# Reordering the one-time buffer clears across the Pool, Scalar and Vector engines and splitting the start semaphore's thresholds

A Trainium2 kernel in raw Bass, reviewed for correctness before it was run.

## The reference

~~~python
import numpy as np
import jax
import jax.numpy as jnp
def _softmax(x, axis=-1):
    return jax.nn.softmax(x, axis=axis)
def _gelu(x):
    return jax.nn.gelu(x, approximate=True)
def _silu(x):
    return jax.nn.silu(x)
def _sigmoid(x):
    return jax.nn.sigmoid(x)
def _layernorm(x, axis=-1, eps=1e-05):
    m = jnp.mean(x, axis=axis, keepdims=True)
    v = jnp.var(x, axis=axis, keepdims=True)
    return (x - m) / jnp.sqrt(v + eps)
def _scatter_add(tgt, idx, src, axis=0):
    return tgt.at[idx].add(src)
def _segment_sum(src, seg, n):
    return jax.ops.segment_sum(src, seg, n)
kernel_name = 'mk_seq_postln_d1_jaxref_r8_4a6538'
def setup_inputs(seed: int=0):
    np.random.seed(seed)
    _w = jnp.asarray
    def _L0_attn_setup():
        import jax, jax.numpy as jnp
        import numpy as np
        D_MODEL = 128
        NUM_HEADS = 16
        HEAD_DIM = D_MODEL // NUM_HEADS
        MAX_SEQ_LEN = 256
        def _rope_tables(seq_len, head_dim):
            inv_freq = 1.0 / 10000.0 ** (jnp.arange(0, head_dim, 2, dtype=jnp.float32) / head_dim)
            pos = jnp.arange(seq_len, dtype=jnp.float32)
            freqs = jnp.einsum('i,j->ij', pos, inv_freq)
            return (jnp.cos(freqs), jnp.sin(freqs))
        def _apply_rope(x, cos_half, sin_half):
            x_even = x[..., ::2]
            x_odd = x[..., 1::2]
            rot_even = x_even * cos_half - x_odd * sin_half
            rot_odd = x_even * sin_half + x_odd * cos_half
            return jnp.stack([rot_even, rot_odd], axis=-1).reshape(x.shape)
        key = jax.random.key(seed)
        ks = jax.random.split(key, 9)
        B, S = (2, 256)
        glorot = lambda k: jax.random.normal(k, (D_MODEL, D_MODEL), dtype=jnp.float32) * (1.0 / np.sqrt(D_MODEL))
        return {'x': jax.random.normal(ks[0], (B, S, D_MODEL), dtype=jnp.float32), 'wq': glorot(ks[1]), 'bq': jnp.zeros((D_MODEL,), jnp.float32), 'wk': glorot(ks[2]), 'bk': jnp.zeros((D_MODEL,), jnp.float32), 'wv': glorot(ks[3]), 'bv': jnp.zeros((D_MODEL,), jnp.float32), 'wo': glorot(ks[4]), 'bo': jnp.zeros((D_MODEL,), jnp.float32)}
    _L0_attn_in = _L0_attn_setup()
    def _L0_ffn_setup():
        import jax, jax.numpy as jnp
        import numpy as np
        H = 128
        E = 8
        B, S = (4, 256)
        key = jax.random.key(seed)
        k1, k2, k3, k4 = jax.random.split(key, 4)
        x = jax.random.normal(k1, (B, S, H), dtype=jnp.float32)
        wg = jax.random.normal(k2, (H, E), dtype=jnp.float32) * 0.02
        W = jax.random.normal(k3, (E, H, H), dtype=jnp.float32) * 0.02
        b = jax.random.normal(k4, (E, H), dtype=jnp.float32) * 0.02
        return {'x': x, 'wg': wg, 'W': W, 'b': b}
    _L0_ffn_in = _L0_ffn_setup()
    _d = {'L0_attn_x': _L0_attn_in['x'], 'L0_attn_wq': _L0_attn_in['wq'], 'L0_attn_bq': _L0_attn_in['bq'], 'L0_attn_wk': _L0_attn_in['wk'], 'L0_attn_bk': _L0_attn_in['bk'], 'L0_attn_wv': _L0_attn_in['wv'], 'L0_attn_bv': _L0_attn_in['bv'], 'L0_attn_wo': _L0_attn_in['wo'], 'L0_attn_bo': _L0_attn_in['bo'], 'L0_ffn_wg': _L0_ffn_in['wg'], 'L0_ffn_W': _L0_ffn_in['W'], 'L0_ffn_b': _L0_ffn_in['b']}
    _x0 = _d['L0_attn_x']
    _d['L0_attn_x'] = jax.random.normal(jax.random.fold_in(jax.random.key(seed), 1), (16, 256, 128), dtype=_x0.dtype)
    del _x0
    return _d
def reference(L0_attn_x, L0_attn_wq, L0_attn_bq, L0_attn_wk, L0_attn_bk, L0_attn_wv, L0_attn_bv, L0_attn_wo, L0_attn_bo, L0_ffn_wg, L0_ffn_W, L0_ffn_b):
    def _L0_attn_ref(x, wq, bq, wk, bk, wv, bv, wo, bo):
        import jax, jax.numpy as jnp
        import numpy as np
        D_MODEL = 128
        NUM_HEADS = 16
        HEAD_DIM = D_MODEL // NUM_HEADS
        MAX_SEQ_LEN = 256
        def _rope_tables(seq_len, head_dim):
            inv_freq = 1.0 / 10000.0 ** (jnp.arange(0, head_dim, 2, dtype=jnp.float32) / head_dim)
            pos = jnp.arange(seq_len, dtype=jnp.float32)
            freqs = jnp.einsum('i,j->ij', pos, inv_freq)
            return (jnp.cos(freqs), jnp.sin(freqs))
        def _apply_rope(x, cos_half, sin_half):
            x_even = x[..., ::2]
            x_odd = x[..., 1::2]
            rot_even = x_even * cos_half - x_odd * sin_half
            rot_odd = x_even * sin_half + x_odd * cos_half
            return jnp.stack([rot_even, rot_odd], axis=-1).reshape(x.shape)
        B, S, _ = x.shape
        q = (x @ wq + bq).reshape(B, S, NUM_HEADS, HEAD_DIM)
        k = (x @ wk + bk).reshape(B, S, NUM_HEADS, HEAD_DIM)
        v = (x @ wv + bv).reshape(B, S, NUM_HEADS, HEAD_DIM)
        cos, sin = _rope_tables(S, HEAD_DIM)
        cos = cos[None, :, None, :]
        sin = sin[None, :, None, :]
        q = _apply_rope(q, cos, sin)
        k = _apply_rope(k, cos, sin)
        q = q.transpose(0, 2, 1, 3)
        k = k.transpose(0, 2, 1, 3)
        v = v.transpose(0, 2, 1, 3)
        scores = jnp.einsum('bhqd,bhkd->bhqk', q, k) / jnp.sqrt(jnp.float32(HEAD_DIM))
        causal = jnp.where(jnp.tril(jnp.ones((S, S), jnp.float32)) == 0, -1000000000.0, 0.0)
        scores = scores + causal
        attn = jax.nn.softmax(scores, axis=-1)
        out = jnp.einsum('bhqk,bhkd->bhqd', attn, v)
        out = out.transpose(0, 2, 1, 3).reshape(B, S, D_MODEL)
        return out @ wo + bo
    def _L0_ffn_ref(x, wg, W, b):
        import jax, jax.numpy as jnp
        import numpy as np
        H = 128
        E = 8
        B, S = (4, 256)
        Bb, Ss, Hh = x.shape
        Ee = wg.shape[1]
        T = Bb * Ss
        C = T // Ee
        xt = x.reshape(T, Hh)
        logits = xt @ wg
        probs = jax.nn.softmax(logits, axis=-1)
        idx = jnp.argmax(probs, axis=-1)
        mask = jax.nn.one_hot(idx, Ee, dtype=xt.dtype)
        locations = jnp.cumsum(mask, axis=0) - mask
        mask = mask * (locations < C).astype(xt.dtype)
        gate = jnp.sum(probs * mask, axis=-1)
        loc_s = jnp.sum(locations * mask, axis=-1).astype(jnp.int32)
        loc_oh = jax.nn.one_hot(loc_s, C, dtype=xt.dtype)
        dispatch = mask[:, :, None] * loc_oh[:, None, :]
        combine = gate[:, None, None] * dispatch
        exp_in = jnp.einsum('tec,th->ech', dispatch, xt)
        exp_out = jnp.einsum('ech,efh->ecf', exp_in, W) + b[:, None, :]
        out = jnp.einsum('tec,ecf->tf', combine, exp_out)
        return out.reshape(Bb, Ss, Hh)
    x = L0_attn_x
    x = _layernorm(x + _L0_attn_ref(x, L0_attn_wq, L0_attn_bq, L0_attn_wk, L0_attn_bk, L0_attn_wv, L0_attn_bv, L0_attn_wo, L0_attn_bo), axis=-1)
    x = _layernorm(x + _L0_ffn_ref(x, L0_ffn_wg, L0_ffn_W, L0_ffn_b), axis=-1)
    return x
_drawn_inputs = setup_inputs
def setup_inputs(seed=0):
    import zlib
    import numpy as np
    out = dict(_drawn_inputs(seed))
    spreads = {'L0_attn_bq': (0.0, 0.456),
     'L0_attn_bk': (0.0, 0.573),
     'L0_attn_bv': (0.0, 0.1),
     'L0_attn_bo': (0.0, 0.1)}
    factors = {'L0_ffn_b': 8.0}
    for name, (base, spread) in spreads.items():
        noise = np.random.default_rng([zlib.crc32(name.encode()), seed]).standard_normal(out[name].shape)
        drawn = base * np.exp(spread * noise) if base else spread * noise
        out[name] = jnp.asarray(drawn.astype(out[name].dtype))
    for name, factor in factors.items():
        out[name] = (out[name] * factor).astype(out[name].dtype)
    return out
~~~

## The kernel before

This version passed the check below.

Parts that the change does not touch are left out, as marked.

~~~python
import numpy as np
import concourse.bass as bass
from concourse import mybir
from contextlib import ExitStack
B, S, D = 16, 256, 128
H, HD = 16, 8
E = 8
TOK_TILES = S // 128
CAPACITY = B * S // E
GROUPS, GH = 4, 4
BLK = 32
NBLK = S // BLK
SCORE_ROWS = GH * 3 * HD
EPS = 1e-5
NEG = -3.0e9
BIG = float(2.0 ** 100)
SCALE = float(1.0 / np.sqrt(np.float32(HD)))
V_PITCH, V_ROW = 160, 640
V_WINDOW = [0, 96, 320, 416]
CHUNKS = [[(j, (2 * h, 2 * h + 1))] for j in range(4) for h in range(2)]
CHUNKS += [[(4, (0, 1, 2, 3))], [(5, (0, 1, 2, 3)), (7, (0, 1, 2, 3))], [(6, (0, 1, 2, 3))]]
NCH = len(CHUNKS)
B_SLOT, PV_SLOT, SLOTS = 2, 3, NCH + 3
EARLY = 1
CONSTS = {}
# ... lines 26 to 32 left out
NCONST = _layout()
# ... lines 34 to 44 left out
def layer_kernel(nc, x, wq, bq, wk, bk, wv, bv, wo, bo, wg, W, b, const, expert_rows, out):
    f32, fr, bf = mybir.dt.float32, mybir.dt.float32r, mybir.dt.bfloat16
    ALU, ACT, AX = mybir.AluOpType, mybir.ActivationFunctionType, mybir.AxisListType
# ... lines 48 to 50 left out
    plain = nc.dram_tensor("plain_parts", shape, f32, kind="Internal").ap()
    turned = nc.dram_tensor("turned_parts", shape, f32, kind="Internal").ap()
    with ExitStack() as ctx:
        def sb(name, shape, dt=f32):
            return ctx.enter_context(nc.sbuf_tensor(name, shape, dt))
        def pb(name, shape):
            return ctx.enter_context(nc.psum_tensor(name, shape, f32))
        def sem(name):
            return ctx.enter_context(nc.semaphore(name))
        cst = sb("cst", [128, NCONST])
        def C(name, rows=slice(0, 128)):
            at, w = CONSTS[name]
            return cst[rows, at:at + w]
        w_in = sb("w_in", [128, 5, 128])
        w_hi, w_lo = sb("w_hi", [128, 5, 128], fr), sb("w_lo", [128, 5, 128], fr)
        bias_rows = sb("bias_rows", [1, 6, 128])
        bias_cols = sb("bias_cols", [128, 5])
        bv_wide = sb("bv_wide", [128, 128])
        wo_in = sb("wo_in", [128, 128])
        out_bias = sb("out_bias", [128, 128])
        PR = 3
        probs = sb("probs", [128, PR, 512])
        w_exp = probs[:, 0:2, :].rearrange("p a (e f) -> p (a e) f", f=128)
        we_hi, we_lo = sb("we_hi", [128, E, 128], fr), sb("we_lo", [128, E, 128], fr)
        wg_in = sb("wg_in", [128, E])
        wg_parts = sb("wg_parts", [128, 2, E], fr)
        rot_cs = sb("rot_cs", [128, 2, 2, S])
        rot_c, rot_s = rot_cs[:, 0], rot_cs[:, 1]
        rows_in = sb("rows_in", [E, E * 128])
        b_row = sb("b_row", [1, E * 128])
        route_rows = sb("route_rows", [128, E * 128], fr)
        ident_bf, mask_a_bf, mask_b_bf = sb("ident_bf", [128, 128], bf), sb("mask_a_bf", [128, BLK], bf), sb("mask_b_bf", [128, BLK], bf)
        stacked_r = sb("stacked_r", [128, BLK], fr)
        before_bf, ones_bf = sb("before_bf", [128, 128], bf), sb("ones_bf", [128, 128], bf)
        zero, act_warm = sb("zero", [128, 1]), sb("act_warm", [128, 1])
        one, minus_half = sb("one", [1, 128]), sb("minus_half", [128, 2])
        x_in = sb("x_in", [128, 2, 128])
        xt_hi = [sb(f"xt_hi{p}", [128, S], fr) for p in range(2)]
        xt_lo = [sb(f"xt_lo{p}", [128, S], fr) for p in range(2)]
        rot = sb("rot", [128, 2, S])
        rot_hi, rot_lo = sb("rot_hi", [128, 2, S], fr), sb("rot_lo", [128, 2, S], fr)
        turn_hi, turn_lo = sb("turn_hi", [128, 2, S], fr), sb("turn_lo", [128, 2, S], fr)
        v_rows = sb("v_rows", [128, 2, 128])
        q_diag = [sb(f"q_diag{p}", [128, GROUPS, GH, S], fr) for p in range(2)]
        k_plain = [sb(f"k_plain{p}", [128, GROUPS, S], fr) for p in range(2)]
        row_max = sb("row_max", [128, NBLK, GROUPS])
        max_wide = sb("max_wide", [128, NBLK, H])
        max_parts = sb("max_parts", [128, NBLK, 2 * H], fr)
        max_rows = sb("max_rows", [32, S], fr)
        v_diag = [sb(f"v_diag{p}", [128, NBLK, V_ROW]) for p in range(2)]
        k_diag = [sb(f"k_diag{p}", [128, GROUPS, GH, S], fr) for p in range(2)]
        q_plain = [sb(f"q_plain{p}", [128, GROUPS, S], fr) for p in range(2)]
        weighted, sums = sb("weighted", [128, S]), sb("sums", [128, S])
        inv_den = sb("inv_den", [128, S])
        attn = sb("attn", [128, S])
        x_res, x_bias = sb("x_res", [128, 2, 128]), sb("x_bias", [128, 2, 128])
        z1, x1, z2 = sb("z1", [128, 2, 128]), sb("x1", [128, 2, 128]), sb("z2", [128, 2, 128])
        y_sel, y_out = sb("y_sel", [128, 2, 128]), sb("y_out", [128, 2, 128])
        st1, mv1, rs1 = sb("st1", [128, 2, 6]), sb("mv1", [128, 2, 2]), sb("rs1", [128, 2])
        st2, mv2, rs2 = sb("st2", [128, 2, 6]), sb("mv2", [128, 2, 2]), sb("rs2", [128, 2])
        x1t_hi, x1t_lo = sb("x1t_hi", [128, S], fr), sb("x1t_lo", [128, S], fr)
        logits = sb("logits", [128, 2, E])
        top, below, e_gate = sb("top", [128, 2]), sb("below", [128, 2, E]), sb("e_gate", [128, 2, E])
        e_sum, gate = sb("e_sum", [128, 2]), sb("gate", [128, 2])
        rank, first = sb("rank", [128, 2, E]), sb("first", [128, 2])
        chosen, chosen_f = sb("chosen", [128, 2, E], bf), sb("chosen_f", [128, 2, E])
        seen = sb("seen", [128, E], bf)
        kept, n_kept, gate_kept = sb("kept", [128, 2, E]), sb("n_kept", [128, 2]), sb("gate_kept", [128, 2])
        route = sb("route", [128, S], fr)
# ... lines 120 to 149 left out
        def diag_block(t, g, j):
            return t[:, g, :, :].rearrange("p h x -> p (h x)")[:, j:GH * S:NBLK]
        def is_step(s, first):
            return isinstance(s, int) and s == first
        def has(t):
# ... lines 155 to 165 left out
            with eng.Fori(0, (B - 4) // 2) as u:
                for k in range(2):
                    step(u * 2 + (3 + k), (3 + k) % 2, lambda o: u + (3 + k + o) // 2)
            for s in range(B - 1, B + 2):
                step(s, s % 2, lambda o: (s + o) // 2)
        W_LOADED, LATE_LOADED = 7 * 16, 5 * 16
        PARTS_WRITTEN = 6 * 16
        Q_HI, Q_LO, K_HI, K_LO = (0, 1), (2,), (1, 2), (0,)
        @block.sync
        def _(sp):
            sp.dma_start(cst[:, :], const).then_inc(s_["tables_loaded"], 16)
            sp.dma_start(x_in[:, :, :], of_seq(x_t, 0)).then_inc(s_["x_loaded"], 16)
            w = s_["w_loaded"]
            for i, a in ((0, wq), (2, wk), (4, wv)):
                sp.dma_start(w_in[:, i, :], a).then_inc(w, 16)
            for i, a in ((0, bq), (2, bk), (4, bv), (5, bo)):
                sp.dma_start(bias_rows[:, i, :], a.rearrange("(o n) -> o n", o=1)).then_inc(w, 16)
            w = s_["late_loaded"]
            sp.dma_start(w_exp[:, :, :], W.rearrange("e f h -> f e h")).then_inc(w, 16)
            sp.dma_start(wo_in[:, :], wo).then_inc(w, 16)
            sp.dma_start(wg_in[:, :], wg).then_inc(w, 16)
            sp.dma_start(b_row[:, :], b.rearrange("(o e) f -> o (e f)", o=1)).then_inc(w, 16)
            sp.dma_start(rows_in[:, :], expert_rows).then_inc(w, 16)
            def store(e):
                after(sp, "out_done", e, 1, 1)
                sp.nop(nofuse=True)
                sp.dma_start(of_seq(out_t, e), y_out[:, :, :]).then_inc(s_["stored"], 16)
            def step(s, p, half):
                a, b, c, d, e = s + 1, s, s - 1, s - 2, s - 3
                q = 1 - p
                if is_step(s, 0):
                    sp.wait_ge(s_["start_pool"], 3)
                if has(a) and not is_step(s, -1):
                    after(sp, "xt_ready", a)
                    sp.dma_start(x_in[:, :, :], of_seq(x_t, a)).then_inc(s_["x_loaded"], 16)
                if has(d):
                    after(sp, "xb_done", d)
                    sp.dma_start(x_res[:, :, :], of_seq(x_t, d)).then_inc(s_["res_loaded"], 16)
                if has(b):
                    after(sp, "pv_ready", b - 2, NCH, NCH)
                    after(sp, "b_parts_written", b, PARTS_WRITTEN, PARTS_WRITTEN)
                    sp.nop(nofuse=True)
                    kp, qp = of_seq(turned, b)[1], of_seq(plain, b)[0]
                    sp.dma_start(q_plain[p][0:SCORE_ROWS, :, :].bitcast(f32), qp.rearrange("g h t d x -> (h t d) g x"))\
                        .then_inc(s_[f"bops_loaded{p}"], 16)
                    for hl in range(GH):
                        sp.dma_start(k_diag[p][24 * hl:24 * hl + 24, :, hl, :].bitcast(f32),
                                     kp[:, hl].rearrange("g t d x -> (t d) g x")).then_inc(s_[f"bops_loaded{p}"], 16)
                if has(a):
                    def write(src, dst, qk, taus, name, done):
                        after(sp, done, a, 1, 1)
                        sp.nop(nofuse=True)
                        for tau in taus:
                            sp.dma_start(of_seq(dst, a)[qk, :, :, tau].rearrange("g h d x -> (g h) d x"),
                                         src[:, qk, :].bitcast(f32)).then_inc(s_[name], 16)
                    write(rot_hi, plain, 1, K_HI, "a_parts_written", "rothi_done")
                    write(turn_hi, turned, 0, Q_HI, "a_parts_written", "turnhi_done")
                    write(rot_lo, plain, 1, K_LO, "a_parts_written", "rotlo_done")
                    write(turn_lo, turned, 0, Q_LO, "a_parts_written", "turnlo_done")
                    write(rot_hi, plain, 0, Q_HI, "b_parts_written", "rothi_done")
                    write(rot_lo, plain, 0, Q_LO, "b_parts_written", "rotlo_done")
                    after(sp, "a_parts_written", a, PARTS_WRITTEN, PARTS_WRITTEN)
                    sp.nop(nofuse=True)
                    qp, kp = of_seq(turned, a)[0], of_seq(plain, a)[1]
                    if is_step(s, -1):
                        sp.wait_ge(s_["start_pool"], 1)
                    after(sp, "a_ready", a - 2, NCH, NCH)
                    sp.dma_start(k_plain[q][0:SCORE_ROWS, :, :].bitcast(f32), kp.rearrange("g h t d x -> (h t d) g x"))\
                        .then_inc(s_[f"aops_loaded{q}"], 16)
                    for hl in range(GH):
                        sp.dma_start(q_diag[q][24 * hl:24 * hl + 24, :, hl, :].bitcast(f32),
                                     qp[:, hl].rearrange("g t d x -> (t d) g x")).then_inc(s_[f"aops_loaded{q}"], 16)
                    if has(e):
                        store(e)
                    write(turn_hi, turned, 1, K_HI, "b_parts_written", "turnhi_done")
                    write(turn_lo, turned, 1, K_LO, "b_parts_written", "turnlo_done")
                elif has(e):
                    store(e)
            all_steps(sp, step)
            store(B - 1)
            sp.wait_ge(s_["stored"], 16 * B)
        @block.gpsimd
        def _(pool):
            def inverse_deviation(mv, rs, n, d):
                after(pool, f"mv{n}_done", d, 2, 2)
                pool.nop(nofuse=True)
                pool.tensor_scalar(rs[:, :], mv[:, :, 1], EPS, None, ALU.add).then_inc(s_[f"ve{n}_done"], 1)
                after(pool, f"ve{n}_done", d, 1, 1)
                pool.tensor_tensor(rs[:, :], rs[:, :], minus_half[:, :], ALU.pow).then_inc(s_[f"rs{n}_done"], 1)
            def output(e):
                inverse_deviation(mv2, rs2, 2, e)
                after(pool, "rs2_done", e, 1, 1)
                after(pool, "stored", e, 16)
                pool.nop(nofuse=True)
                for t in range(2):
                    last = pool.tensor_scalar(y_out[:, t, :], z2[:, t, :], mv2[:, t, 0:1], rs2[:, t:t + 1],
                                              ALU.subtract, ALU.mult)
                last.then_inc(s_["out_done"], 1)
            pool.memset(minus_half[:, :], -0.5)
            pool.memset(q_diag[0][:, :, :, :].bitcast(f32), 0.0)
            pool.memset(k_plain[0][:, :, :].bitcast(f32), 0.0).then_inc(s_["start_pool"], 1)
            pool.memset(route_rows[:, :].bitcast(f32), 0.0)
            def start_late():
                pool.memset(k_diag[0][:, :, :, :].bitcast(f32), 0.0)
                pool.memset(q_plain[0][:, :, :].bitcast(f32), 0.0).then_inc(s_["start_pool"], 1)
                pool.memset(k_diag[1][:, :, :, :].bitcast(f32), 0.0)
                pool.memset(q_plain[1][:, :, :].bitcast(f32), 0.0)
                pool.memset(q_diag[1][:, :, :, :].bitcast(f32), 0.0)
                pool.memset(k_plain[1][:, :, :].bitcast(f32), 0.0)
                pool.memset(seen[:, :], 0.0).then_inc(s_["start_pool"], 1)
            def step(s, p, half):
                a, b, c, d, e = s + 1, s, s - 1, s - 2, s - 3
                if has(d):
                    after(pool, "res_loaded", d, 16, 16)
                    after(pool, "z1_done", d)
                    if is_step(s, 2):
                        pool.wait_ge(s_["late_dve"], 4)
                    pool.tensor_tensor(x_bias[:, :, :], x_res[:, :, :],
                                       out_bias[:, :].unsqueeze(1).broadcast_to([128, 2, 128]), ALU.add)\
                        .then_inc(s_["xb_done"], 1)
                    inverse_deviation(mv1, rs1, 1, d)
                if has(a):
                    after(pool, "rothi_done", a, 1, 1)
                    parts_free(pool, a)
                    pool.tensor_tensor(rot_lo[:, :, :], rot[:, :, :], rot_hi[:, :, :].bitcast(f32), ALU.subtract)\
                        .then_inc(s_["rotlo_done"], 1)
                if is_step(s, -1):
                    start_late()
                if has(e):
                    output(e)
                if has(b):
                    after(pool, "vrows_done", b, 1, 1)
                    after(pool, "pv_ready", b - 2, NCH, NCH)
                    if has(e):
                        after(pool, "out_done", e, 1, 1)
                    elif has(a):
                        after(pool, "rotlo_done", a, 1, 1)
                    pool.nop(nofuse=True)
                    for jj in range(4):
                        for hl in range(GH):
                            dst = v_diag[p][BLK * hl:BLK * hl + BLK, jj:NBLK:4, :].rearrange("p t (g c) -> p t g c", c=V_PITCH)
                            src = v_rows[BLK * jj:BLK * jj + BLK, :, :].rearrange("p t (g c) -> p t g c", g=GROUPS)
                            last = pool.tensor_copy(dst[:, :, :, HD * hl:HD * hl + HD], src[:, :, :, HD * hl:HD * hl + HD])
                    last.then_inc(s_["v_done"], 1)
                    after(pool, "v_done", b, 1, 1)
                if has(d):
                    after(pool, "loc_ready", d, 1, 1)
                    for t in range(TOK_TILES):
                        pool.tensor_tensor(seen[:, :], seen[:, :], chosen[:, t, :], ALU.add).then_inc(s_["seen_done"], 1)
                        after(pool, "seen_done", d, 2, t + 1)
            all_steps(pool, step)
            output(B - 1)
        @block.scalar
        def _(act):
            def start_late():
                act.wait_ge(s_["start_dve"], 1)
                act.activation(v_diag[1][:, :, :], zero[:, :].unsqueeze(2).broadcast_to([128, NBLK, V_ROW]), ACT.Copy)\
                    .then_inc(s_["start_act"], 1)
                act.wait_ge(s_["tables_loaded"], 16)
                for p in range(2):
                    act.wait_ge(s_["start_pool"], 2 + p)
                    for g in range(GROUPS):
                        last = act.activation(
                            k_diag[p][SCORE_ROWS:128, g, :, :],
                            C("max_sel", slice(SCORE_ROWS, 128))[:, GH * g:GH * g + GH].unsqueeze(2).broadcast_to([32, GH, S]),
                            ACT.Copy)
                    last.then_inc(s_["start_act"], 1)
            act.wait_ge(s_["start_dve"], 1)
            act.activation(act_warm[:, :], zero[:, :], ACT.Copy)
            def step(s, p, half):
                a, b, c, d = s + 1, s, s - 1, s - 2
                q = 1 - p
                for slot in range(SLOTS):
                    k = slot - B_SLOT
                    if has(c) and 0 <= k < NCH:
                        n = columns_of(CHUNKS[k])
                        after(act, "b_ready", c, NCH, k + 1)
                        after(act, "pv_ready", c, NCH, k + 1 - PR)
                        act.activation(probs[:, k % PR, 0:n], ps_b[k % 2][:, 0:n], ACT.Exp, scale=SCALE)\
                            .then_inc(s_["exp_done"], 1)
                    if slot == 1 and has(a):
                        after(act, "xt_ready", a, 1, 1)
                        after(act, "v_ready", a - 2, 1, 1)
                        act.activation(xt_hi[q][:, :], ps_m[:, 1, 0:S], ACT.Copy).then_inc(s_["xh_done"], 1)
                    if slot == 7 and has(d):
                        after(act, "x1t_ready", d, 1, 1)
                        act.activation(x1t_hi[:, :], ps_n[:, 0:S], ACT.Copy).then_inc(s_["x1h_done"], 1)
                    if slot == 8 and has(b):
                        after(act, "v_ready", b, 1, 1)
                        after(act, "v_done", b)
                        act.activation(v_rows[:, :, :], ps_m[:, 0, 0:256].rearrange("p (t c) -> p t c", t=2), ACT.Copy)\
                            .then_inc(s_["vrows_done"], 1)
                    if slot == 5 and has(a):
                        after(act, "rot_done", a, 1, 1)
                        parts_free(act, a)
                        act.activation(rot_hi[:, :, :], rot[:, :, :], ACT.Copy).then_inc(s_["rothi_done"], 1)
                        act.activation(turn_hi[:, :, :].rearrange("p i (r j) -> p i j r", j=NBLK),
                                       rot[:, :, :].rearrange("p i (j r) -> p i j r", j=NBLK), ACT.Copy)\
                            .then_inc(s_["turnhi_done"], 1)
                    if slot == 6 and has(a):
                        after(act, "rotlo_done", a, 1, 1)
                        act.activation(turn_lo[:, :, :].rearrange("p i (r j) -> p i j r", j=NBLK),
                                       rot_lo[:, :, :].bitcast(f32).rearrange("p i (j r) -> p i j r", j=NBLK), ACT.Copy)\
                            .then_inc(s_["turnlo_done"], 1)
                    if slot == 6 and is_step(s, -1):
                        start_late()
                    if slot == 11 and has(b):
                        after(act, "ex_ready", b, 1, 1)
                        after(act, "maxrows_loaded", b, 16)
                        for i in range(4):
                            last = act.activation(max_rows[:, :].rearrange("m (i2 i r) -> m i i2 r", i2=2, i=4)[:, i],
                                                  ps_n[32 * i:32 * i + 32, 0:2 * BLK].rearrange("m (i2 r) -> m i2 r", i2=2),
                                                  ACT.Copy)
                        last.then_inc(s_["maxrows_done"], 1)
                        after(act, "maxrows_done", b, 1, 1)
                        after(act, "pv_ready", b - 2, NCH, NCH)
                        act.dma_start(q_plain[p][SCORE_ROWS:128, :, :].bitcast(f32),
                                      max_rows[:, :].bitcast(f32).unsqueeze(1).broadcast_to([32, GROUPS, S]))\
                            .then_inc(s_["maxrows_loaded"], 16)
                    if slot == 13 and has(c):
                        after(act, "pv_ready", c, NCH, NCH)
                        after(act, "normed", c)
                        for to, at, done in ((sums, 32, "sums_copied"), (weighted, 0, "pv_copied")):
                            for g in range(GROUPS):
                                rows = 64 * (g % 2) + at
                                last = act.activation(to[32 * g:32 * g + 32, :], ps_pv[rows:rows + 32, g // 2, :], ACT.Copy)
                            last.then_inc(s_[done], 1)
                    if slot == 10 and has(d):
                        after(act, "below_done", d, 1, 1)
                        act.activation(e_gate[:, :, :], below[:, :, :], ACT.Exp).then_inc(s_["egate_done"], 1)
            all_steps(act, step)
        @block.vector
        def _(dve):
            dve.memset(zero[:, :], 0.0).then_inc(s_["start_dve"], 1)
            dve.memset(one[:, :], 1.0)
            dve.wait_ge(s_["w_loaded"], W_LOADED)
            for i in (0, 2):
                for t, rows in ((w_in, 128), (bias_rows, 1)):
                    src, dst = (t[0:rows, i + o, :].rearrange("p (m two) -> p m two", two=2) for o in (0, 1))
                    dve.tensor_scalar(dst[:, :, 0], src[:, :, 1], -1.0, None, ALU.mult)
                    last = dve.tensor_copy(dst[:, :, 1], src[:, :, 0])
            last.then_inc(s_["swapped"], 1)
            dve.wait_ge(s_["swapped"], 1)
            dve.tensor_copy(w_hi[:, :, :], w_in[:, :, :]).then_inc(s_["w_split"], 1)
            dve.wait_ge(s_["w_split"], 1)
            dve.tensor_tensor(w_lo[:, :, :], w_in[:, :, :], w_hi[:, :, :].bitcast(f32), ALU.subtract)\
                .then_inc(s_["w_split"], 1)
            dve.wait_ge(s_["bias_ps"], 1)
            dve.tensor_copy(bias_cols[:, :], ps_n[:, 0:5]).then_inc(s_["bias_done"], 1)
            dve.wait_ge(s_["bias_done"], 1)
            def start_late():
                dve.tensor_copy(bv_wide[:, :], bias_cols[:, 4:5].broadcast_to([128, 128])).then_inc(s_["late_dve"], 1)
                dve.tensor_copy(ident_bf[:, :], C("ident"))
                dve.tensor_copy(mask_a_bf[:, :], C("mask_a"))
                dve.tensor_copy(mask_b_bf[:, :], C("mask_b"))
                dve.tensor_copy(stacked_r[:, :], C("stacked"))
                dve.tensor_copy(before_bf[:, :], C("before"))
                dve.memset(ones_bf[:, :], 1.0)
                dve.memset(route[:, :].bitcast(f32), 1.0)
                dve.memset(v_diag[0][:, :, :], 0.0).then_inc(s_["start_dve"], 1)
                dve.wait_ge(s_["late_pe"], 1)
                turned_w = ps_m[:, :, :].rearrange("p a (e f) -> p (a e) f", e=4)
                dve.tensor_copy(we_hi[:, :, :], turned_w).then_inc(s_["late_dve"], 1)
                dve.wait_ge(s_["late_dve"], 2)
                dve.tensor_tensor(we_lo[:, :, :], turned_w, we_hi[:, :, :].bitcast(f32), ALU.subtract)\
                    .then_inc(s_["late_dve"], 1)
                dve.wait_ge(s_["late_pe"], 2)
                dve.tensor_copy(out_bias[:, :], ps_n[:, 0:128]).then_inc(s_["late_dve"], 1)
                dve.wait_ge(s_["late_loaded"], LATE_LOADED)
                dve.tensor_copy(wg_parts[:, 0, :], wg_in[:, :])
                dve.wait_ge(s_["start_pool"], 2)
                dve.tensor_copy(route_rows[0:E, :], rows_in[:, :])
                dve.tensor_copy(route_rows[32:33, :], b_row[:, :]).then_inc(s_["late_dve"], 1)
                dve.wait_ge(s_["late_dve"], 5)
                dve.tensor_tensor(route_rows[64:65, :], b_row[:, :], route_rows[32:33, :].bitcast(f32), ALU.subtract)
                dve.tensor_tensor(wg_parts[:, 1, :], wg_in[:, :], wg_parts[:, 0, :].bitcast(f32), ALU.subtract)\
                    .then_inc(s_["late_dve"], 1)
                dve.wait_ge(s_["start_dve"], 2)
                dve.wait_ge(s_["start_act"], 1)
                for p in range(2):
                    for g in range(GROUPS):
                        last = dve.tensor_copy(v_diag[p][:, :, V_PITCH * g + 32:V_PITCH * g + 64],
                                               C("head_cols")[:, 0:32].unsqueeze(1).broadcast_to([128, NBLK, 32]))
                last.then_inc(s_["late_dve"], 1)
            def norm_stats(z, st, mv, n, d):
                for t in range(2):
                    dve.bn_stats(st[:, t, :], z[:, t, :]).then_inc(s_[f"st{n}_done"], 1)
                for t in range(2):
                    after(dve, f"st{n}_done", d, 2, t + 1)
                    dve.nop(nofuse=True)
# ... lines 456 to 465 left out
            def step(s, p, half):
                a, b, c, d, e = s + 1, s, s - 1, s - 2, s - 3
                q = 1 - p
                for slot in range(SLOTS):
                    t, k = maxima_at(slot, a, b)
                    if t is not None:
# ... lines 472 to 475 left out
                        for j, gs in CHUNKS[k]:
                            n = len(gs) * width(j)
                            last = dve.tensor_reduce(row_max[:, NBLK - 1 - j, gs[0]:gs[-1] + 1],
                                                     ps_a[k % 2][:, col:col + n].rearrange("p (g x) -> p g x", g=len(gs)),
                                                     AX.X, ALU.max)
# ... lines 481 to 496 left out
                    if slot == 3 and has(a):
# ... lines 498 to 509 left out
                        dve.tensor_tensor(rot[:, :, :], rot_c[:, :, :], rot_s[:, :, :], ALU.add).then_inc(s_["rot_done"], 1)
                    if slot == 4 and is_step(s, -1):
                        start_late()
                    if slot == 4 and has(d):
# ... lines 514 to 530 left out
                    if slot == 9 and has(d):
# ... lines 532 to 536 left out
                        after(dve, "top_done", d, 1, 1)
                        dve.tensor_tensor(below[:, :, :], logits[:, :, :], top[:, :].unsqueeze(2).broadcast_to([128, 2, E]),
                                          ALU.subtract).then_inc(s_["below_done"], 1)
                        after(dve, "below_done", d, 1, 1)
                        dve.scalar_tensor_tensor(out=rank[:, :, :], in0=below[:, :, :], scalar=0.0,
                                                 in1=C("tie").unsqueeze(1).broadcast_to([128, 2, E]),
                                                 op0=ALU.is_ge, op1=ALU.mult).then_inc(s_["rank_done"], 1)
                        after(dve, "rank_done", d, 1, 1)
                        dve.tensor_reduce(first[:, :], rank[:, :, :], AX.X, ALU.max).then_inc(s_["first_done"], 1)
                        after(dve, "first_done", d, 1, 1)
                        after(dve, "seen_done", d, 2)
                        dve.tensor_tensor(chosen[:, :, :], rank[:, :, :], first[:, :].unsqueeze(2).broadcast_to([128, 2, E]),
                                          ALU.is_equal)
                        dve.tensor_tensor(chosen_f[:, :, :], rank[:, :, :], first[:, :].unsqueeze(2).broadcast_to([128, 2, E]),
                                          ALU.is_equal).then_inc(s_["chosen_done"], 1)
                    if slot == 10 and has(b):
                        after(dve, "a_taken", b, NCH, NCH)
                        dve.tensor_tensor(max_wide[:, :, :].rearrange("p i (g h) -> p (i g) h", g=GROUPS),
                                          row_max[:, :, :].rearrange("p i g -> p (i g)").unsqueeze(2).broadcast_to([128, NBLK * GROUPS, GH]),
                                          C("head_is").unsqueeze(1).broadcast_to([128, NBLK * GROUPS, GH]), ALU.mult)\
                            .then_inc(s_["widened"], 1)
                        after(dve, "widened", b, 1, 1)
# ... lines 559 to 585 left out
        def _(pe):
# ... lines 587 to 606 left out
            def masks(dst, chunk, rows, at_end):
                col = 0
                for j, gs in chunk:
                    n = len(gs) * width(j)
                    v = dst[:, col:col + n].rearrange("p (g x) -> p g x", g=len(gs))
                    v = v[:, :, width(j) - BLK:width(j)] if at_end else v[:, :, 0:BLK]
                    mm = pe.matmul(v, ident_bf[:, :], rows[:, :].unsqueeze(1).broadcast_to([128, len(gs), BLK]),
                                   start=False, stop=True, skip_group_check=True)
                    col += n
                return mm
            def step(s, p, half):
                a, b, c, d = s + 1, s, s - 1, s - 2
                q = 1 - p
                for slot in range(SLOTS):
                    k = slot - B_SLOT
                    if has(c) and 0 <= k < NCH:
                        if k == 0:
                            after(pe, f"bops_loaded{q}", half(-1), 80, 80)
                            if is_step(s, 1):
                                pe.wait_ge(s_["start_act"], 3)
                            after(pe, "maxrows_loaded", c, 16, 16)
                        after(pe, "exp_done", c, NCH, k - 1)
                        for i, (j, g, col) in enumerate(parts_of(CHUNKS[k])):
                            pe.matmul(ps_b[k % 2][:, col:col + width(j)], diag_block(k_diag[q], g, j),
                                      q_plain[q][:, g, BLK * j:S], start=(i == 0), stop=False, skip_group_check=True)
                        masks(ps_b[k % 2], CHUNKS[k], mask_b_bf, False).then_inc(s_["b_ready"], 1)
                    t, k = maxima_at(slot, a, b)
                    if t is not None:
# ... lines 635 to 638 left out
                        for i, (j, g, col) in enumerate(parts_of(CHUNKS[k])):
                            pe.matmul(ps_a[k % 2][:, col:col + width(j)], diag_block(q_diag[at], g, NBLK - 1 - j),
                                      k_plain[at][:, g, 0:width(j)], start=(i == 0), stop=False, skip_group_check=True)
                        masks(ps_a[k % 2], CHUNKS[k], mask_a_bf, True).then_inc(s_["a_ready"], 1)
                    k = slot - PV_SLOT
                    if has(c) and 0 <= k < NCH:
# ... lines 645 to 648 left out
                        for j, g, col in parts_of(CHUNKS[k]):
                            mm = pe.matmul(ps_pv[:, g // 2, BLK * j:S], v_diag[q][:, j, V_WINDOW[g]:V_WINDOW[g] + 128],
                                           probs[:, k % PR, col:col + width(j)], start=(j == 0 and g == 0),
                                           stop=(k == NCH - 1), skip_group_check=True)
# ... lines 653 to 660 left out
                    if slot == 2 and has(a):
                        after(pe, "xl_done", a, 1, 1)
                        if is_step(s, -1):
                            pe.wait_ge(s_["w_split"], 2)
                        for i in range(2):
# ... lines 666 to 668 left out
                        mm.then_inc(s_["qk_ready"], 1)
                    if slot == 4 and is_step(s, -1):
                        start_late()
                    if slot == 4 and has(d):
# ... lines 673 to 697 left out
                    if slot == 11 and has(b):
                        after(pe, "parted", b, 2, 2)
                        if has(d):
                            after(pe, "logits_done", d, 1, 1)
                        for i in range(NBLK // 4):
                            mm = pe.matmul(ps_n[:, BLK * i:BLK * i + BLK],
                                           max_parts[:, 4 * i:4 * i + 4, :].rearrange("p i m -> p (i m)"), stacked_r[:, :],
                                           start=(i == 0), stop=True, skip_group_check=True)
                        mm.then_inc(s_["ex_ready"], 1)
                    if slot == 11 and has(d):
# ... lines 708 to 710 left out
                        for t in range(2):
                            terms = [(before_bf, chosen[:, t, :]), (ones_bf, seen[:, :])] + [(ones_bf, chosen[:, 0, :])] * t
                            for i, (l, r) in enumerate(terms):
                                pe.matmul(ps_loc[:, t, :], l[:, :], r, start=(t == 0 and i == 0), stop=(i == len(terms) - 1),
# ... lines 715 to 759 left out
_INS = ['L0_attn_x', 'L0_attn_wq', 'L0_attn_bq', 'L0_attn_wk', 'L0_attn_bk', 'L0_attn_wv', 'L0_attn_bv', 'L0_attn_wo',
        'L0_attn_bo', 'L0_ffn_wg', 'L0_ffn_W', 'L0_ffn_b']
def kernel(**inputs):
# ... lines 763 to 773 left out
    for name, a in arrays.items():
        args.append(nc.dram_tensor(name, a.shape, _mybir.dt.from_np(a.dtype), kind="ExternalInput").ap())
    args.append(nc.dram_tensor("out_0_dram", (B, S, D), _mybir.dt.float32, kind="ExternalOutput").ap())
# ... lines 777 to 780 left out
~~~

## The change

The change moves the one-time clears earlier and lets each consumer wait only for the clears it needs. Pool clears the set-0 operands before the first step. It then clears the set-1 A operands, followed by `seen` and the set-1 B operands, so `start_pool` now counts to 4 instead of 3. The Scalar engine's throwaway warm-up activation is replaced by the real clear of `v_diag[1]`, and the Vector engine clears `v_diag[0]` while it would otherwise wait for weights.

~~~diff
--- before.py
+++ after.py
@@ -81,9 +81,9 @@
         route_rows = sb("route_rows", [128, E * 128], fr)
         ident_bf, mask_a_bf, mask_b_bf = sb("ident_bf", [128, 128], bf), sb("mask_a_bf", [128, BLK], bf), sb("mask_b_bf", [128, BLK], bf)
         stacked_r = sb("stacked_r", [128, BLK], fr)
         before_bf, ones_bf = sb("before_bf", [128, 128], bf), sb("ones_bf", [128, 128], bf)
-        zero, act_warm = sb("zero", [128, 1]), sb("act_warm", [128, 1])
+        zero = sb("zero", [128, 1])
         one, minus_half = sb("one", [1, 128]), sb("minus_half", [128, 2])
         x_in = sb("x_in", [128, 2, 128])
         xt_hi = [sb(f"xt_hi{p}", [128, S], fr) for p in range(2)]
         xt_lo = [sb(f"xt_lo{p}", [128, S], fr) for p in range(2)]
@@ -192,17 +192,17 @@
                 sp.dma_start(of_seq(out_t, e), y_out[:, :, :]).then_inc(s_["stored"], 16)
             def step(s, p, half):
                 a, b, c, d, e = s + 1, s, s - 1, s - 2, s - 3
                 q = 1 - p
-                if is_step(s, 0):
-                    sp.wait_ge(s_["start_pool"], 3)
                 if has(a) and not is_step(s, -1):
                     after(sp, "xt_ready", a)
                     sp.dma_start(x_in[:, :, :], of_seq(x_t, a)).then_inc(s_["x_loaded"], 16)
                 if has(d):
                     after(sp, "xb_done", d)
                     sp.dma_start(x_res[:, :, :], of_seq(x_t, d)).then_inc(s_["res_loaded"], 16)
                 if has(b):
+                    if is_step(s, 0) or is_step(s, 1):
+                        sp.wait_ge(s_["start_pool"], 2 + 2 * b)
                     after(sp, "pv_ready", b - 2, NCH, NCH)
                     after(sp, "b_parts_written", b, PARTS_WRITTEN, PARTS_WRITTEN)
                     sp.nop(nofuse=True)
                     kp, qp = of_seq(turned, b)[1], of_seq(plain, b)[0]
@@ -226,10 +226,10 @@
                     write(rot_lo, plain, 0, Q_LO, "b_parts_written", "rotlo_done")
                     after(sp, "a_parts_written", a, PARTS_WRITTEN, PARTS_WRITTEN)
                     sp.nop(nofuse=True)
                     qp, kp = of_seq(turned, a)[0], of_seq(plain, a)[1]
-                    if is_step(s, -1):
-                        sp.wait_ge(s_["start_pool"], 1)
+                    if is_step(s, -1) or is_step(s, 0):
+                        sp.wait_ge(s_["start_pool"], 1 + 2 * a)
                     after(sp, "a_ready", a - 2, NCH, NCH)
                     sp.dma_start(k_plain[q][0:SCORE_ROWS, :, :].bitcast(f32), kp.rearrange("g h t d x -> (h t d) g x"))\
                         .then_inc(s_[f"aops_loaded{q}"], 16)
                     for hl in range(GH):
@@ -264,16 +264,16 @@
             pool.memset(minus_half[:, :], -0.5)
             pool.memset(q_diag[0][:, :, :, :].bitcast(f32), 0.0)
             pool.memset(k_plain[0][:, :, :].bitcast(f32), 0.0).then_inc(s_["start_pool"], 1)
             pool.memset(route_rows[:, :].bitcast(f32), 0.0)
+            pool.memset(k_diag[0][:, :, :, :].bitcast(f32), 0.0)
+            pool.memset(q_plain[0][:, :, :].bitcast(f32), 0.0).then_inc(s_["start_pool"], 1)
             def start_late():
-                pool.memset(k_diag[0][:, :, :, :].bitcast(f32), 0.0)
-                pool.memset(q_plain[0][:, :, :].bitcast(f32), 0.0).then_inc(s_["start_pool"], 1)
+                pool.memset(q_diag[1][:, :, :, :].bitcast(f32), 0.0)
+                pool.memset(k_plain[1][:, :, :].bitcast(f32), 0.0).then_inc(s_["start_pool"], 1)
+                pool.memset(seen[:, :], 0.0)
                 pool.memset(k_diag[1][:, :, :, :].bitcast(f32), 0.0)
-                pool.memset(q_plain[1][:, :, :].bitcast(f32), 0.0)
-                pool.memset(q_diag[1][:, :, :, :].bitcast(f32), 0.0)
-                pool.memset(k_plain[1][:, :, :].bitcast(f32), 0.0)
-                pool.memset(seen[:, :], 0.0).then_inc(s_["start_pool"], 1)
+                pool.memset(q_plain[1][:, :, :].bitcast(f32), 0.0).then_inc(s_["start_pool"], 1)
             def step(s, p, half):
                 a, b, c, d, e = s + 1, s, s - 1, s - 2, s - 3
                 if has(d):
                     after(pool, "res_loaded", d, 16, 16)
@@ -317,22 +317,20 @@
             output(B - 1)
         @block.scalar
         def _(act):
             def start_late():
-                act.wait_ge(s_["start_dve"], 1)
-                act.activation(v_diag[1][:, :, :], zero[:, :].unsqueeze(2).broadcast_to([128, NBLK, V_ROW]), ACT.Copy)\
-                    .then_inc(s_["start_act"], 1)
                 act.wait_ge(s_["tables_loaded"], 16)
                 for p in range(2):
-                    act.wait_ge(s_["start_pool"], 2 + p)
+                    act.wait_ge(s_["start_pool"], 2 + 2 * p)
                     for g in range(GROUPS):
                         last = act.activation(
                             k_diag[p][SCORE_ROWS:128, g, :, :],
                             C("max_sel", slice(SCORE_ROWS, 128))[:, GH * g:GH * g + GH].unsqueeze(2).broadcast_to([32, GH, S]),
                             ACT.Copy)
                     last.then_inc(s_["start_act"], 1)
             act.wait_ge(s_["start_dve"], 1)
-            act.activation(act_warm[:, :], zero[:, :], ACT.Copy)
+            act.activation(v_diag[1][:, :, :], zero[:, :].unsqueeze(2).broadcast_to([128, NBLK, V_ROW]), ACT.Copy)\
+                .then_inc(s_["start_act"], 1)
             def step(s, p, half):
                 a, b, c, d = s + 1, s, s - 1, s - 2
                 q = 1 - p
                 for slot in range(SLOTS):
@@ -397,8 +395,9 @@
         @block.vector
         def _(dve):
             dve.memset(zero[:, :], 0.0).then_inc(s_["start_dve"], 1)
             dve.memset(one[:, :], 1.0)
+            dve.memset(v_diag[0][:, :, :], 0.0).then_inc(s_["start_dve"], 1)
             dve.wait_ge(s_["w_loaded"], W_LOADED)
             for i in (0, 2):
                 for t, rows in ((w_in, 128), (bias_rows, 1)):
                     src, dst = (t[0:rows, i + o, :].rearrange("p (m two) -> p m two", two=2) for o in (0, 1))
@@ -421,9 +420,8 @@
                 dve.tensor_copy(stacked_r[:, :], C("stacked"))
                 dve.tensor_copy(before_bf[:, :], C("before"))
                 dve.memset(ones_bf[:, :], 1.0)
                 dve.memset(route[:, :].bitcast(f32), 1.0)
-                dve.memset(v_diag[0][:, :, :], 0.0).then_inc(s_["start_dve"], 1)
                 dve.wait_ge(s_["late_pe"], 1)
                 turned_w = ps_m[:, :, :].rearrange("p a (e f) -> p (a e) f", e=4)
                 dve.tensor_copy(we_hi[:, :, :], turned_w).then_inc(s_["late_dve"], 1)
                 dve.wait_ge(s_["late_dve"], 2)
~~~

## The check

The check is the build for the chip, then a run in the instruction-level simulator with its race detector on. The run must end, and the outputs must be finite and agree with the reference within bounds. The ways it can end:

A. it passes
B. a data race: two accesses to the same memory (SBUF, PSUM or DRAM) that nothing orders, a PSUM bank conflict among them
C. a semaphore race: a wait that different increments can meet, or an increment or clear that is not ordered with a wait and can change what the wait sees
D. deadlock or hang: instructions wait on each other for ever, whether the build finds the cycle, the simulator stops, or the run times out
E. NaN or inf turns up in an output or on the way
F. wrong values: finite, but they differ from the reference by more than the check allows
G. a read of memory that was never written or still holds another tile's data, or an access out of bounds
H. the build refuses the kernel: no space, an operand or instruction that the hardware rules do not allow, or a check of the builder such as low-precision accumulation
I. the chip stops the program with an error

## The review, before the run

**`start_pool` counts.** Pool increments it four times, in program order:
- 1 follows `q_diag[0]`, `k_plain[0]`.
- 2 follows `route_rows`, `k_diag[0]`, `q_plain[0]`.
- 3 follows `q_diag[1]`, `k_plain[1]`.
- 4 follows `seen`, `k_diag[1]`, `q_plain[1]`.

**SP waits.** In the A branch, `1 + 2 * a` gives 1 at s=-1 (a=0, q=0) and 3 at s=0 (a=1, q=1). These are the set-0 and set-1 A operands that the next DMAs write. In the B branch, `2 + 2 * b` gives 2 at s=0 (p=0) and 4 at s=1 (p=1), again matching. `is_step` is true only for Python integers, and the loop body starts at step 3, so no symbolic step reaches these waits. Dropping the wait for 3 at the top of step 0 frees the `x_in` load, which touches no cleared buffer, and lets the B loads at b=0 go after 2, which covers the set-0 buffers they write.

**Scalar waits.** `2 + 2 * p` gives 2 and 4, each after the matching `k_diag[p]` clear and before `max_sel` goes into rows 96 to 127. SP's DMA writes rows 0 to 95, so the two are disjoint. The Scalar queue's own DMA into `q_plain[p][SCORE_ROWS:128]` comes at b≥0, after Scalar has already waited for 4.

**Vector wait.** `dve.wait_ge(s_["start_pool"], 2)` guards `route_rows`. That clear still precedes the second increment.

**`seen`.** It no longer carries an increment of its own, but it precedes the fourth. PE reads it first at s=2, slot 11. At s=1 PE waits `start_act` 3, which Scalar gives only after `start_pool` 4. Pool's own later add waits `loc_ready`, which follows that PE work, so it is ordered too.

**`start_act`.** The order is unchanged: 1 for `v_diag[1]`, then 2 and 3 for the two `max_sel` writes. Vector waits 1 before writing the head columns, and PE waits 3.

**`v_diag[1]`.** Scalar reads `zero` after `start_dve` 1. Pool's first write into it, at b=1, follows `vrows_done`, a later Scalar instruction. Vector's head columns wait for `start_act` 1.

**`v_diag[0]`.** The clear moves earlier in the Vector stream, so any chain that followed its old position also follows the new one. Vector's same-engine overwrite still has `dve.wait_ge(s_["start_dve"], 2)`.

**Same semaphore, several increments.** Each start semaphore is raised by one engine in order, so a threshold names one increment.

**Deadlock.** Pool's early clears wait for nothing. Its `start_late` follows `rotlo_done` for a=0, and Scalar's slot 6 reads that before its own `start_late`. Scalar can therefore wait for 4 without blocking Pool. SP's writes at s=-1 need `turnlo_done`, also issued before Scalar's `start_late`. No cycle appears.

**Removed warm-up.** Nothing shown reads `act_warm`. The clear is a Copy too, and the Trainium skill's "ScalarE: Activation LUTs" lists copy among the functions in every table set. Values cannot change.

**Uninitialised reads and numerics.** Every buffer cleared before is still cleared over its full extent. No arithmetic changes, and SBUF use falls slightly.

**Least trust: `dve.memset(v_diag[0][:, :, :], 0.0).then_inc(s_["start_dve"], 1)`.** In its old place it followed the unsignalled copies of `ident_bf`, the masks, `stacked_r`, `before_bf`, and the memsets of `ones_bf` and `route`. `start_dve` 2 therefore used to imply that those were ready, and it no longer does. A PE wait on that value before its first `masks` call would now let PE read `ident_bf` too early.

The SP, Pool and Scalar blocks contain no such wait. The only shown wait for 2 is Vector's own, for the head columns. PE's prelude is not shown. A wait there on `late_dve` at 2 or above would still cover the copies, because `we_hi` follows them. The late weight transposes and the bias product already use `late_pe` and `late_dve` for hand-over, so that is the likelier link.

Chances: A 0.86, B 0.06, C 0.02, D 0.02, E 0.005, F 0.01, G 0.015, H 0.005, I 0.005.

Forecast: A.

## The result

The version passed the check.

## Which parts matter

Each of these was run through the same check:

- the change without its part at lines 196 to 205 (from `if is_step(s, 0):`) of the kernel before: passed the check
- the change without its part at lines 268 to 326 (from `def start_late():`) of the kernel before: failed with a data race ("RaceCondition: Single-core race (core 0) / WRITE(v_diag1) without proper synchronization with prior op WRITE(v_diag1) which is Activation instruction #6, but this WRITE is only synchronized with Activation instructions through #3. / Prior Instruction I-907 : ACT Activation wait:S[start_dve]>=1 out=[dt.float32@v_diag1_set:[[5120, 128], [1, 5120]]] in=[dt.float32@zero_set:[[1, 128], [0, 8], [0, 640]], 0, 1, 0] func=ActivationFunctionType.Copy  update:S[start_act]++1")
- the change without its part at lines 401 to 425 (from `dve.wait_ge(s_["w_loaded"], W_LOADED)`) of the kernel before: passed the check

## Why

The full change passed. What it moves is one-time setup, so the points to check are whether every consumer is still ordered after the clear it needs, and whether a threshold can now be met by a different increment.

**`start_pool`, thresholds against order.** Pool raises it four times:
- 1 after `q_diag[0]`, `k_plain[0]`
- 2 after `k_diag[0]`, `q_plain[0]`
- 3 after `q_diag[1]`, `k_plain[1]`
- 4 after `k_diag[1]`, `q_plain[1]`

Scalar's `act.wait_ge(s_["start_pool"], 2 + 2 * p)` gives 2 and 4, each after the clear of the matching `k_diag[p]`. The old `2 + p` would have given 3 for p=1. In the new Pool order that comes before the clear of `k_diag[1]`, so the `max_sel` write into rows 96 to 127 could meet the clear (not run).

**SP's loads into the cleared operands.** The new waits match the counts, but at s=0 and s=1 they are not the only order. Without the part at lines 196 to 205, the old wait for 3 at the top of step 0 is back and the B branch has no wait for 4 before the DMAs into `k_diag[1]` and `q_plain[1]`. That version passed, although 3 does not cover the clears of those two buffers.

A second chain explains it. At s=0, a=1, SP runs `write(rot_lo, plain, 1, K_LO, "a_parts_written", "rotlo_done")`. Pool issues the `rot_lo` for a=1 in its step 0, after `start_late()` in step -1. Having seen that `rotlo_done`, SP is behind all of Pool's clears. The same argument suggests that `1 + 2 * a` at s=0 is also covered, but leaving that wait out was not run.

**`v_diag[1]` and `start_act`.** This is the one place where a part left out failed, and the reason lies in what stayed. That part ends at line 326. Leaving it out restores Pool's old order and the old clear inside Scalar's `start_late`, and keeps the new clear that replaced `act_warm`. Scalar then clears `v_diag[1]` twice and raises `start_act` each time.

Vector's `dve.wait_ge(s_["start_act"], 1)` is met by the first clear, so the head-column copies may run against the second. At s=-1 Scalar's activations are the early clear, `xt_hi`, `rot_hi`, `turn_hi`, `turn_lo`, then the second clear. Counted from 1, that is the "Activation instruction #6" of the message.

"Only synchronized with Activation instructions through #3" fits Vector's `start_pool` wait for 2. In the restored order that increment follows Pool's `rot_lo`, which waited for `rothi_done`, number 3. The message does not name the writer's engine, so this is an inference from the counts.

In the real change there is one clear, one increment before the two `max_sel` increments, and threshold 1 means that clear. The failed run does not show that the old arrangement was wrong. It shows that the clear cannot stand in both places while Vector waits for `start_act` 1.

**`v_diag[0]`.** The version without the part at lines 401 to 425 keeps the clear in its late place and passed, and so did the early place. Either position is ordered. `dve.wait_ge(s_["start_dve"], 2)` still stands before the head columns. The early increment no longer implies that `ident_bf` and its neighbours are written, and the pass shows that nothing exercised in the run relied on that.

**No cycle.** Scalar issues `rot_hi`, `turn_hi` and `turn_lo` before it waits for 4. In step -1 Pool's `start_late` follows its `rot_lo`, which needs `rothi_done`. Pool's clears wait for nothing after that.

**Not settled.** The runs do not say how much time the move saves, nor which of the remaining new waits are strictly needed. The run with the mixed Scalar block stopped at the race. In that version Pool counts only to 3 while SP still waits for 4 at s=1, and the run does not show how that would have ended.

## On a chip

One increment on the last clear of a group of two or three stands for the whole group, so on a chip it rests on Pool finishing the earlier clears first. The skill's GPSIMD page supports this: each core goes to the next instruction when its share of the last is done, and an instruction completes only when all eight cores have. No chip run is shown, and the gain in start-up time is open.

## The review in hindsight

The forecast was right. The deciding steps were the count of the four `start_pool` increments against `1 + 2 * a`, `2 + 2 * b` and `2 + 2 * p`, and the remark that "a threshold names one increment". In the failing run threshold 1 still named one increment, but with two clears of `v_diag[1]` that increment no longer covered the last one.

There is one real gap. Under "SP waits" the review treats the new thresholds as what orders the loads. It did not notice that `rotlo_done` for a=1 already places SP behind Pool's `start_late`. The run without lines 196 to 205 passed, so the wait for 4 in the B branch was a second cover. The printed order of Pool's `step` shows it: `start_late()` runs in step -1, and the `rot_lo` for a=1 follows in step 0.

The place of least trust, the early `v_diag[0]` clear, was a fair doubt about what `start_dve` 2 used to imply. Both positions passed.

## What to carry to other kernels

When a one-time clear moves, list each semaphore's increments in the new order and recompute every threshold that waits on them. Check that the old copy of the clear is gone: a second clear with a second increment can let the first one satisfy a waiter while the second is still to come. A wait that can be left out without failure may be covered by a later increment of the same engine, so find that increment before calling the wait either needed or useless.
